# Eight-batch self-attention in raw Bass: five hand-scheduled engine programs with split fp32r operands and shared PSUM banks

A Trainium2 kernel in raw Bass, reviewed for correctness before it was run.

## The reference

~~~python
import numpy as np
import jax
import jax.numpy as jnp
def _softmax(x, axis=-1):
    return jax.nn.softmax(x, axis=axis)
def _gelu(x):
    return jax.nn.gelu(x, approximate=True)
def _silu(x):
    return jax.nn.silu(x)
def _sigmoid(x):
    return jax.nn.sigmoid(x)
def _layernorm(x, axis=-1, eps=1e-05):
    m = jnp.mean(x, axis=axis, keepdims=True)
    v = jnp.var(x, axis=axis, keepdims=True)
    return (x - m) / jnp.sqrt(v + eps)
def _scatter_add(tgt, idx, src, axis=0):
    return tgt.at[idx].add(src)
def _segment_sum(src, seg, n):
    return jax.ops.segment_sum(src, seg, n)
kernel_name = 'mk_conv_seq_d1_conv_nchw256_r2_e01132'
def setup_inputs(seed: int=0):
    np.random.seed(seed)
    _w = jnp.asarray
    def _rec_inputs():
        import jax
        import jax.numpy as jnp
        _gk = jax.random.key(seed)
        x = 7.22e-05 + 1 * jax.random.normal(jax.random.fold_in(_gk, 1), (8, 128, 32, 32), jnp.float32)
        return x
    x = _rec_inputs()
    def _L0_conv_setup():
        import jax, jax.numpy as jnp
        import numpy as np
        B, C, CI, H, W = (8, 128, 64, 32, 32)
        key = jax.random.key(seed)
        ks = jax.random.split(key, 8)
        s = 0.05
        return {'x': jax.random.normal(ks[0], (B, C, H, W), dtype=jnp.float32), 'Wq': jax.random.normal(ks[1], (CI, C), dtype=jnp.float32) * s, 'bq': jax.random.normal(ks[2], (CI,), dtype=jnp.float32) * s, 'Wk': jax.random.normal(ks[3], (CI, C), dtype=jnp.float32) * s, 'bk': jax.random.normal(ks[4], (CI,), dtype=jnp.float32) * s, 'Wv': jax.random.normal(ks[5], (C, C), dtype=jnp.float32) * s, 'bv': jax.random.normal(ks[6], (C,), dtype=jnp.float32) * s, 'gamma': jnp.zeros((1,), dtype=jnp.float32) + 0.5}
    _L0_conv_all = _L0_conv_setup()
    _L0_conv_in = {k: v for k, v in _L0_conv_all.items() if k in ('Wq', 'bq', 'Wk', 'bk', 'Wv', 'bv', 'gamma')}
    del _L0_conv_all
    return {'x': x, 'L0_conv_Wq': _L0_conv_in['Wq'], 'L0_conv_bq': _L0_conv_in['bq'], 'L0_conv_Wk': _L0_conv_in['Wk'], 'L0_conv_bk': _L0_conv_in['bk'], 'L0_conv_Wv': _L0_conv_in['Wv'], 'L0_conv_bv': _L0_conv_in['bv'], 'L0_conv_gamma': _L0_conv_in['gamma']}
def reference(x, L0_conv_Wq, L0_conv_bq, L0_conv_Wk, L0_conv_bk, L0_conv_Wv, L0_conv_bv, L0_conv_gamma):
    import jax
    import jax.numpy as jnp
    def _L0_conv_ref(x, Wq, bq, Wk, bk, Wv, bv, gamma):
        import jax, jax.numpy as jnp
        import numpy as np
        B, C, CI, H, W = (8, 128, 64, 32, 32)
        b, c, h, w = x.shape
        n = h * w
        xf = x.reshape(b, c, n)
        q = jnp.einsum('oc,bcn->bon', Wq, xf) + bq[None, :, None]
        k = jnp.einsum('oc,bcn->bon', Wk, xf) + bk[None, :, None]
        v = jnp.einsum('oc,bcn->bon', Wv, xf) + bv[None, :, None]
        attn = jnp.einsum('bci,bcj->bij', q, k)
        attn = jax.nn.softmax(attn, axis=-1)
        out = jnp.einsum('bcn,bmn->bcm', v, attn).reshape(b, c, h, w)
        return gamma * out + x
    def _gn(v, G=32, eps=1e-05):
        B_, C_, H_, W_ = v.shape
        g = v.reshape(B_, G, C_ // G, H_, W_)
        m = jnp.mean(g, axis=(2, 3, 4), keepdims=True)
        s = jnp.var(g, axis=(2, 3, 4), keepdims=True)
        return ((g - m) / jnp.sqrt(s + eps)).reshape(v.shape)
    def _ln_c(v, eps=1e-06):
        m = jnp.mean(v, axis=1, keepdims=True)
        s = jnp.var(v, axis=1, keepdims=True)
        return (v - m) / jnp.sqrt(s + eps)
    def _ln_t(v, eps=1e-05):
        m = jnp.mean(v, axis=-1, keepdims=True)
        s = jnp.var(v, axis=-1, keepdims=True)
        return (v - m) / jnp.sqrt(s + eps)
    def _to_tokens(v):
        B_, C_, H_, W_ = v.shape
        return v.reshape(B_, C_, H_ * W_).transpose(0, 2, 1)
    def _from_tokens(t, like):
        B_, C_, H_, W_ = like.shape
        return t.transpose(0, 2, 1).reshape(B_, C_, H_, W_)
    x = _L0_conv_ref(x, L0_conv_Wq, L0_conv_bq, L0_conv_Wk, L0_conv_bk, L0_conv_Wv, L0_conv_bv, L0_conv_gamma)
    return x
_drawn_inputs = setup_inputs
def setup_inputs(seed=0):
    import zlib
    import numpy as np
    out = dict(_drawn_inputs(seed))
    spreads = {}
    factors = {'L0_conv_bq': 4.162, 'L0_conv_bk': 8.0}
    for name, (base, spread) in spreads.items():
        noise = np.random.default_rng([zlib.crc32(name.encode()), seed]).standard_normal(out[name].shape)
        drawn = base * np.exp(spread * noise) if base else spread * noise
        out[name] = jnp.asarray(drawn.astype(out[name].dtype))
    for name, factor in factors.items():
        out[name] = (out[name] * factor).astype(out[name].dtype)
    return out
~~~

## The kernel

A first version; none has passed the check yet.

The kernel computes the attention block for eight images. Each batch has sixteen score/exponential/sum steps, and the next batch's projections, row maxima and output turns are slotted between them by the `JOBS` table. Accuracy close to fp32 comes from splitting q, k, the exponentials and v into an fp32r high part and a rest. The negated row maximum enters the score matmul as two extra contraction rows. All ordering uses counting semaphores whose wait values are computed from the batch index, and `job_before` derives which read-out a PSUM bank must wait for.

~~~python
from collections import namedtuple
from contextlib import ExitStack
import concourse.bass as bass
import concourse.mybir as mybir
BATCHES = 8
CHANNELS = 128
HEAD = 64
PIXELS = 32 * 32
TILE = 128
CHUNK = 512
CHUNKS = PIXELS // CHUNK
TILES = PIXELS // TILE
CHUNK_TILES = CHUNK // TILE
STEPS = CHUNKS * TILES
AHEAD = 2
RING = 4
VCOLS = 2 * CHANNELS + 2
MASK_ROWS = 2
IDENTITY_MADE = 2
SETUP_MADE = 14
WEIGHT_LOADS = 7
JOBS = {
    0: ["v0_next", "mx4"], 1: ["mx5"], 2: ["mx6"], 3: ["mx7"], 4: ["qk_next"], 5: ["mt1"],
    7: ["out_prev"], 8: ["v1_next"], 9: ["mx0_next"], 10: ["mx1_next"], 11: ["mx2_next"],
    12: ["mx3_next"], 13: ["mt0_next"], 14: ["out_this"],
}
PROLOGUE_JOBS = ["qk_next", "v0_next", "v1_next", "mx0_next", "mx1_next", "mx2_next", "mx3_next", "mt0_next"]
BANKS = {"qk": (0, 1), "v0": (0,), "v1": (0,), "mt0": (0,), "mt1": (0,), "out": (1,)}
def banks_of(job):
    return (0, 1) if job.startswith("mx") else BANKS[job.split("_")[0]]
def bank_order(bank, jobs):
    return [j for j in jobs if bank in banks_of(j)]
Batch = namedtuple("Batch", "pair parity")
def index(b):
    return 2 * b.pair + b.parity
def after(b):
    return Batch(b.pair, 1) if b.parity == 0 else Batch(b.pair + 1, 0)
def before(b):
    return Batch(b.pair, 0) if b.parity == 1 else Batch(b.pair - 1, 1)
def over_batches(engine, batch_body):
    batch_body(Batch(0, 0), False, True)
    with engine.Fori(0, BATCHES // 2 - 1) as pair:
        batch_body(Batch(pair, 1), True, True)
        batch_body(Batch(pair + 1, 0), True, True)
    batch_body(Batch(BATCHES // 2 - 1, 1), True, False)
def jobs_of(step, has_prev, has_next):
    return [j for j in JOBS.get(step, []) if (has_prev or j != "out_prev") and (has_next or not j.endswith("_next"))]
def wait(engine, semaphore, count):
    if isinstance(count, int) and count <= 0:
        return
    engine.wait_ge(semaphore, count)
def job_before(bank, job, b, has_prev, has_next):
    prologue = bank_order(bank, PROLOGUE_JOBS)
    if b is None:
        i = prologue.index(job)
        return (prologue[i - 1], None) if i else (None, None)
    order = bank_order(bank, [j for s in range(STEPS) for j in jobs_of(s, has_prev, has_next)])
    i = order.index(job)
    if i:
        return order[i - 1], b
    if not has_prev:
        return prologue[-1], None
    return bank_order(bank, [j for s in range(STEPS) for j in JOBS.get(s, [])])[-1], before(b)
def attention_program(nc, x, Wq, bq, Wk, bk, Wv, bv, gamma, out):
    fp32 = mybir.dt.float32
    fp32r = mybir.dt.float32r
    bf16 = mybir.dt.bfloat16
    ALU = mybir.AluOpType
    ACT = mybir.ActivationFunctionType
    AX = mybir.AxisListType
    x_dram = x.rearrange("b c h w -> b c (h w)")
    out_dram = out.rearrange("b c h w -> b c (h w)")
    with ExitStack() as ctx:
        def sbuf(name, shape, dtype):
            return ctx.enter_context(nc.sbuf_tensor(name, shape, dtype))
        def psum(name, shape, dtype):
            return ctx.enter_context(nc.psum_tensor(name, shape, dtype))
        def sem(name):
            return ctx.enter_context(nc.semaphore(name))
        identity = sbuf("identity", [128, 128], fp32)
        identity_r = sbuf("identity_r", [128, 128], fp32r)
        w_qk = sbuf("w_qk", [2 * HEAD, CHANNELS], fp32)
        w_v = sbuf("w_v", [CHANNELS, CHANNELS], fp32)
        w_qk_t = sbuf("w_qk_t", [CHANNELS, 2 * HEAD], fp32)
        w_v_t = sbuf("w_v_t", [CHANNELS, CHANNELS], fp32)
        b_qk = sbuf("b_qk", [2 * HEAD, 1], fp32)
        b_v = sbuf("b_v", [CHANNELS, 1], fp32)
        gamma_col = sbuf("gamma_col", [128, 1], fp32)
        gamma_bv = sbuf("gamma_bv", [128, 1], fp32)
        x_sb = sbuf("x_sb", [CHANNELS, 2, PIXELS], fp32)
        x_bias = sbuf("x_bias", [CHANNELS, 2, PIXELS], fp32)
        qk_hi = sbuf("qk_hi", [2 * HEAD, PIXELS], fp32r)
        qk_lo = sbuf("qk_lo", [2 * HEAD, PIXELS], fp32r)
        q_hihi = [sbuf(f"q_hihi{p}", [128, PIXELS], fp32r) for p in range(2)]
        k_hilo = [sbuf(f"k_hilo{p}", [128, PIXELS], fp32r) for p in range(2)]
        q_lomax = [sbuf(f"q_lomax{p}", [128, PIXELS], fp32r) for p in range(2)]
        k_hione = [sbuf(f"k_hione{p}", [128, PIXELS], fp32r) for p in range(2)]
        values = [sbuf(f"values{p}", [TILE, TILES, VCOLS], fp32r) for p in range(2)]
        values_b = [sbuf(f"values_b{p}", [TILE, TILES, CHANNELS + 2], bf16) for p in range(2)]
        neg_max = sbuf("neg_max", [TILE, TILES], fp32)
        neg_max_split = sbuf("neg_max_split", [TILE, 2, TILES], fp32r)
        weight = sbuf("weight", [TILE, RING, CHUNK], fp32)
        weight_hi = sbuf("weight_hi", [TILE, RING, CHUNK], fp32r)
        weight_lo = sbuf("weight_lo", [TILE, RING, CHUNK], bf16)
        low_sum = sbuf("low_sum", [TILE, CHUNK_TILES, CHANNELS], fp32)
        total = sbuf("total", [TILE, CHUNK_TILES, CHANNELS], fp32)
        one_over = sbuf("one_over", [TILE, CHUNK_TILES], fp32)
        scaled = sbuf("scaled", [TILE, CHUNK_TILES, CHANNELS], fp32)
        y_sb = sbuf("y_sb", [CHANNELS, CHUNKS, CHUNK], fp32)
        scores = psum("scores", [TILE, 2, CHUNK], fp32)
        sums = psum("sums", [TILE, CHUNK_TILES, CHUNK], fp32)
        work = psum("work", [128, 2 * CHUNK], fp32)
        weights_loaded = sem("weights_loaded")
        x_loaded = [sem(f"x_loaded{p}") for p in range(2)]
        spread_loaded = [sem(f"spread_loaded{p}") for p in range(2)]
        y_stored = [sem(f"y_stored{h}") for h in range(CHUNKS)]
        pool_setup = sem("pool_setup")
        x_bias_done = sem("x_bias_done")
        values_b_done = sem("values_b_done")
        scaled_done = sem("scaled_done")
        w_turned = sem("w_turned")
        qk_done = sem("qk_done")
        v_done = sem("v_done")
        mx_done = sem("mx_done")
        mt_done = sem("mt_done")
        scores_done = sem("scores_done")
        sums_step = sem("sums_step")
        sums_done = sem("sums_done")
        out_turned = sem("out_turned")
        qk_hi_done = sem("qk_hi_done")
        v_hi_done = sem("v_hi_done")
        weight_hi_done = sem("weight_hi_done")
        low_sum_done = sem("low_sum_done")
        max_rows_done = sem("max_rows_done")
        w_ready = sem("w_ready")
        qk_lo_done = sem("qk_lo_done")
        v_lo_done = sem("v_lo_done")
        neg_max_done = sem("neg_max_done")
        neg_max_hi_done = sem("neg_max_hi_done")
        neg_max_split_done = sem("neg_max_split_done")
        weight_lo_done = sem("weight_lo_done")
        sums_freed = sem("sums_freed")
        y_done = sem("y_done")
        block = ctx.enter_context(nc.Block())
        def bank(i):
            return work[:, i * CHUNK:(i + 1) * CHUNK]
        def chunk(h):
            return slice(h * CHUNK, (h + 1) * CHUNK)
        def tile(t):
            return slice(t * TILE, (t + 1) * TILE)
        @block.sync
        def _(sp):
            def image(dram, b):
                n = index(b)
                return dram[n] if isinstance(n, int) else dram[bass.ds(sp.snap(n), 1)].rearrange("b c n -> (b c) n")
            def x_of(b):
                return image(x_dram, b)
            def load_x(b, source):
                sp.dma_start(x_sb[:, b.parity], source).then_inc(x_loaded[b.parity], 16)
            def spread(b):
                p, done = b.parity, spread_loaded[b.parity]
                sp.wait_ge(qk_hi_done, CHUNKS * index(b) + CHUNKS)
                sp.dma_start(q_hihi[p][0:HEAD, :].bitcast(fp32), qk_hi[0:HEAD, :].bitcast(fp32)).then_inc(done, 16)
                sp.dma_start(k_hilo[p][0:HEAD, :].bitcast(fp32), qk_hi[HEAD:2 * HEAD, :].bitcast(fp32)).then_inc(done, 16)
                sp.dma_start(q_hihi[p][HEAD:2 * HEAD, :].bitcast(fp32), qk_hi[0:HEAD, :].bitcast(fp32)).then_inc(done, 16)
                sp.dma_start(k_hione[p][0:HEAD, :].bitcast(fp32), qk_hi[HEAD:2 * HEAD, :].bitcast(fp32)).then_inc(done, 16)
                sp.wait_ge(qk_lo_done, CHUNKS * index(b) + CHUNKS)
                sp.dma_start(k_hilo[p][HEAD:2 * HEAD, :].bitcast(fp32), qk_lo[HEAD:2 * HEAD, :].bitcast(fp32)).then_inc(done, 16)
                sp.dma_start(q_lomax[p][0:HEAD, :].bitcast(fp32), qk_lo[0:HEAD, :].bitcast(fp32)).then_inc(done, 16)
            def store_y(b, h):
                place = image(out_dram, b)
                sp.wait_ge(y_done, CHUNKS * index(b) + h + 1)
                sp.dma_start(place[:, chunk(h)], y_sb[:, h]).then_inc(y_stored[h], 16)
            def batch(b, has_prev, has_next, load):
                if load:
                    source = x_of(after(after(b)))
                    sp.wait_ge(values_b_done, CHUNKS * index(b) + CHUNKS)
                    load_x(after(after(b)), source)
                if has_next:
                    spread(after(b))
                if has_prev:
                    store_y(before(b), 1)
                store_y(b, 0)
            load_x(Batch(0, 0), x_of(Batch(0, 0)))
            sp.dma_start(b_qk[0:HEAD, :], bq.rearrange("(p a) -> p a", a=1)).then_inc(weights_loaded, 16)
            sp.dma_start(b_qk[HEAD:2 * HEAD, :], bk.rearrange("(p a) -> p a", a=1)).then_inc(weights_loaded, 16)
            sp.dma_start(b_v[:, :], bv.rearrange("(p a) -> p a", a=1)).then_inc(weights_loaded, 16)
            sp.dma_start(gamma_col[:, :], gamma.rearrange("(p a) -> p a", a=1).broadcast_to([128, 1])).then_inc(weights_loaded, 16)
            load_x(Batch(0, 1), x_of(Batch(0, 1)))
            spread(Batch(0, 0))
            batch(Batch(0, 0), False, True, True)
            with sp.Fori(0, BATCHES // 2 - 2) as pair:
                batch(Batch(pair, 1), True, True, True)
                batch(Batch(pair + 1, 0), True, True, True)
            batch(Batch(2, 1), True, True, True)
            batch(Batch(3, 0), True, True, False)
            batch(Batch(3, 1), True, False, False)
            store_y(Batch(3, 1), 1)
            for h in range(CHUNKS):
                sp.wait_ge(y_stored[h], 16 * BATCHES)
        @block.gpsimd
        def _(pool):
            pool.memset(identity[:, :], 0.0).then_inc(pool_setup, 1)
            pool.wait_ge(pool_setup, 1)
            pool.affine_select(out=identity[:, :], in_=identity[:, :], compare_op=ALU.not_equal, fill=1.0,
                               base=0, pattern=[[-1, 128]], channel_multiplier=1).then_inc(pool_setup, 1)
            pool.wait_ge(pool_setup, IDENTITY_MADE)
            pool.tensor_scalar(identity_r[:, :], identity[:, :], 0.0, 1.0, ALU.add, ALU.mult).then_inc(pool_setup, 1)
            made = IDENTITY_MADE + 1
            for p in range(2):
                pool.wait_ge(pool_setup, made)
                pool.memset(values[p][:, :, 2 * CHANNELS:VCOLS].bitcast(fp32), 1.0).then_inc(pool_setup, 1)
                pool.memset(values_b[p][:, :, CHANNELS:CHANNELS + 2], 1.0).then_inc(pool_setup, 1)
                pool.wait_ge(pool_setup, made + 2)
                pool.memset(q_lomax[p][HEAD:128, :].bitcast(fp32), 0.0).then_inc(pool_setup, 1)
                pool.memset(k_hione[p][HEAD:128, :].bitcast(fp32), 0.0).then_inc(pool_setup, 1)
                pool.wait_ge(pool_setup, made + 4)
                pool.memset(k_hione[p][HEAD:HEAD + MASK_ROWS, :].bitcast(fp32), 1.0).then_inc(pool_setup, 1)
                made += 5
            pool.wait_ge(pool_setup, made)
            pool.wait_ge(weights_loaded, 16 * WEIGHT_LOADS)
            pool.tensor_scalar(gamma_bv[:, :], b_v[:, :], gamma_col[:, :], 1.0, ALU.mult, ALU.mult).then_inc(pool_setup, 1)
            pool.wait_ge(pool_setup, SETUP_MADE)
            def add_bias(b):
                pool.wait_ge(x_loaded[b.parity], 16 * b.pair + 16)
                wait(pool, y_done, CHUNKS * (index(b) - 1))
                pool.tensor_scalar(x_bias[:, b.parity], x_sb[:, b.parity], gamma_bv[:, :], 1.0,
                                   ALU.add, ALU.mult).then_inc(x_bias_done, 1)
            def round_values(b, half):
                tiles = slice(half * CHUNK_TILES, (half + 1) * CHUNK_TILES)
                pool.wait_ge(v_hi_done, CHUNKS * index(b) + half + 1)
                pool.tensor_scalar(values_b[b.parity][:, tiles, 0:CHANNELS],
                                   values[b.parity][:, tiles, CHANNELS:2 * CHANNELS], 0.0, 1.0,
                                   ALU.add, ALU.mult).then_inc(values_b_done, 1)
            def scale(b, h):
                pool.wait_ge(sums_freed, CHUNKS * index(b) + h + 1)
                wait(pool, out_turned, CHUNKS * index(b) + h)
                for it in range(CHUNK_TILES):
                    last = pool.tensor_scalar(scaled[:, it], total[:, it], one_over[:, it:it + 1], gamma_col[:, :],
                                              ALU.mult, ALU.mult)
                last.then_inc(scaled_done, 1)
            def batch(b, has_prev, has_next):
                if has_next:
                    round_values(after(b), 0)
                if has_prev:
                    scale(before(b), 1)
                if has_next:
                    add_bias(after(b))
                    round_values(after(b), 1)
                scale(b, 0)
            add_bias(Batch(0, 0))
            round_values(Batch(0, 0), 0)
            round_values(Batch(0, 0), 1)
            for n in range(BATCHES):
                batch(Batch(n // 2, n % 2), n > 0, n < BATCHES - 1)
            scale(Batch(BATCHES // 2 - 1, 1), 1)
        @block.tensor
        def _(pe):
            pe.wait_ge(pool_setup, IDENTITY_MADE)
            pe.wait_ge(weights_loaded, 16 * WEIGHT_LOADS)
            pe.transpose(bank(0)[:, 0:128], w_qk[:, :], identity[:, :]).then_inc(w_turned, 1)
            pe.transpose(bank(1)[:, 0:128], w_v[:, :], identity[:, :]).then_inc(w_turned, 1)
            pe.wait_ge(w_ready, 2)
            def wait_read_out(bank_used, job, b):
                n = Batch(0, 0) if b is None else after(b)
                if job is None:
                    pe.wait_ge(w_ready, 2)
                elif job == "qk_next":
                    pe.wait_ge(qk_lo_done, CHUNKS * index(n) + bank_used + 1)
                elif job in ("v0_next", "v1_next"):
                    pe.wait_ge(v_lo_done, CHUNKS * index(n) + int(job[1]) + 1)
                elif job.startswith("mx"):
                    pe.wait_ge(neg_max_done, TILES * index(n if job.endswith("_next") else b) + int(job[2]) + 1)
                elif job.startswith("mt"):
                    pe.wait_ge(max_rows_done, CHUNKS * index(n if job.endswith("_next") else b) + int(job[2]) + 1)
                elif job == "out_prev":
                    pe.wait_ge(y_done, CHUNKS * index(b))
                elif job == "out_this":
                    pe.wait_ge(y_done, CHUNKS * index(b) + 1)
            def take_bank(i, job, b, flags):
                wait_read_out(i, *job_before(i, job, b, *flags))
            def project_qk(n, takes):
                pe.wait_ge(x_loaded[n.parity], 16 * n.pair + 16)
                for h in range(CHUNKS):
                    take_bank(h, "qk_next", *takes)
                    pe.matmul(bank(h), w_qk_t[:, :], x_sb[:, n.parity, chunk(h)], start=True, stop=True).then_inc(qk_done, 1)
            def project_v(n, half, takes):
                pe.wait_ge(x_loaded[n.parity], 16 * n.pair + 16)
                take_bank(0, f"v{half}_next", *takes)
                for t in range(CHUNK_TILES):
                    last = pe.matmul(bank(0)[:, tile(t)], x_sb[:, n.parity, tile(half * CHUNK_TILES + t)], w_v_t[:, :],
                                     start=True, stop=True)
                last.then_inc(v_done, 1)
            def max_scores(n, t, job, takes):
                p = n.parity
                pe.wait_ge(spread_loaded[p], 96 * n.pair + 96)
                for h in range(CHUNKS):
                    if h == 0 or job_before(0, job, takes[0], *takes[1]) != job_before(1, job, takes[0], *takes[1]):
                        take_bank(h, job, *takes)
                    last = pe.matmul(bank(h), q_hihi[p][:, tile(t)], k_hilo[p][:, chunk(h)], start=True, stop=True)
                last.then_inc(mx_done, 1)
            def turn_max(n, h, job, takes):
                pe.wait_ge(neg_max_split_done, CHUNKS * index(n) + h + 1)
                take_bank(0, job, *takes)
                for t in range(CHUNK_TILES):
                    last = pe.transpose(bank(0)[0:2, tile(t)].bitcast(fp32r), neg_max_split[:, :, h * CHUNK_TILES + t],
                                        identity_r[:, :])
                last.then_inc(mt_done, 1)
            def turn_out(n, h, job, takes):
                pe.wait_ge(scaled_done, CHUNKS * index(n) + h + 1)
                take_bank(1, job, *takes)
                for it in range(CHUNK_TILES):
                    last = pe.transpose(bank(1)[:, tile(it)], scaled[:, it], identity[:, :])
                last.then_inc(out_turned, 1)
            def do_job(job, b, n, takes):
                if job == "qk_next":
                    project_qk(n, takes)
                elif job in ("v0_next", "v1_next"):
                    project_v(n, int(job[1]), takes)
                elif job.startswith("mx"):
                    max_scores(n if job.endswith("_next") else b, int(job[2]), job, takes)
                elif job.startswith("mt"):
                    turn_max(n if job.endswith("_next") else b, int(job[2]), job, takes)
                elif job == "out_prev":
                    turn_out(before(b), 1, job, takes)
                elif job == "out_this":
                    turn_out(b, 0, job, takes)
            def score_tile(b, k):
                h, j, p = k // TILES, k % TILES, b.parity
                if k % TILES == 0:
                    pe.wait_ge(max_rows_done, CHUNKS * index(b) + h + 1)
                wait(pe, weight_hi_done, STEPS * index(b) + k - 1)
                pe.matmul(scores[:, k % 2], k_hilo[p][:, tile(j)], q_hihi[p][:, chunk(h)], start=True, stop=False)
                pe.matmul(scores[:, k % 2], k_hione[p][:, tile(j)], q_lomax[p][:, chunk(h)],
                          start=False, stop=True).then_inc(scores_done, 1)
            def weighted_sums(b, k):
                h, j, p, r = k // TILES, k % TILES, b.parity, k % RING
                g = STEPS * index(b) + k
                if j % CHUNK_TILES == 0 and h == 0:
                    half = j // CHUNK_TILES
                    pe.wait_ge(v_lo_done, CHUNKS * index(b) + half + 1)
                    pe.wait_ge(values_b_done, CHUNKS * index(b) + half + 1)
                pe.wait_ge(weight_hi_done, g + 1)
                if j == 0:
                    wait(pe, sums_freed, CHUNKS * index(b) + h)
                def hi(stop):
                    for it in range(CHUNK_TILES):
                        last = pe.matmul(sums[:, it, 0:VCOLS], weight_hi[:, r, tile(it)], values[p][:, j],
                                         start=(j == 0), stop=stop)
                    return last
                def lo():
                    pe.wait_ge(weight_lo_done, g + 1)
                    for it in range(CHUNK_TILES):
                        last = pe.matmul(sums[:, it, CHANNELS:VCOLS], weight_lo[:, r, tile(it)], values_b[p][:, j],
                                         start=False, stop=False)
                    return last
                if j < TILES - 1:
                    hi(False)
                    lo().then_inc(sums_step, 1)
                else:
                    lo().then_inc(sums_step, 1)
                    hi(True).then_inc(sums_done, 1)
            for job in PROLOGUE_JOBS:
                if job == "mt0_next":
                    pe.wait_ge(pool_setup, SETUP_MADE)
                do_job(job, None, Batch(0, 0), (None, (False, False)))
            for k in range(AHEAD):
                score_tile(Batch(0, 0), k)
            def batch(b, has_prev, has_next):
                for k in range(STEPS):
                    if k + AHEAD < STEPS:
                        score_tile(b, k + AHEAD)
                    elif has_next:
                        score_tile(after(b), k + AHEAD - STEPS)
                    for job in jobs_of(k, has_prev, has_next):
                        do_job(job, b, after(b), (b, (has_prev, has_next)))
                    weighted_sums(b, k)
            over_batches(pe, batch)
            last_batch = Batch(BATCHES // 2 - 1, 1)
            pe.wait_ge(scaled_done, CHUNKS * BATCHES)
            wait_read_out(1, "out_this", last_batch)
            for it in range(CHUNK_TILES):
                last = pe.transpose(bank(1)[:, tile(it)], scaled[:, it], identity[:, :])
            last.then_inc(out_turned, 1)
        @block.scalar
        def _(act):
            act.dma_start(w_qk[0:HEAD, :], Wq).then_inc(weights_loaded, 16)
            act.dma_start(w_qk[HEAD:2 * HEAD, :], Wk).then_inc(weights_loaded, 16)
            act.dma_start(w_v[:, :], Wv).then_inc(weights_loaded, 16)
            act.wait_ge(weights_loaded, 16 * WEIGHT_LOADS)
            def round_qk(n):
                for h in range(CHUNKS):
                    act.wait_ge(qk_done, CHUNKS * index(n) + h + 1)
                    if h == 0:
                        m = before(n)
                        if not isinstance(index(n), int) or index(n) > 0:
                            act.wait_ge(spread_loaded[m.parity], 96 * m.pair + 96)
                    act.activation(qk_hi[:, chunk(h)], bank(h), ACT.Identity, bias=b_qk[:, :]).then_inc(qk_hi_done, 1)
            def round_v(n, half):
                act.wait_ge(v_done, CHUNKS * index(n) + half + 1)
                wait(act, sums_step, STEPS * (index(n) - 1))
                act.activation(values[n.parity][:, half * CHUNK_TILES:(half + 1) * CHUNK_TILES, CHANNELS:2 * CHANNELS],
                               bank(0).rearrange("p (t c) -> p t c", c=CHANNELS), ACT.Copy).then_inc(v_hi_done, 1)
            def write_max_rows(n, h):
                act.wait_ge(mt_done, CHUNKS * index(n) + h + 1)
                done = act.activation(q_lomax[n.parity][HEAD:HEAD + MASK_ROWS, chunk(h)], bank(0)[0:2, :], ACT.Copy)
                done.then_inc(max_rows_done, 1)
            def do_job(job, b, n):
                if job == "qk_next":
                    round_qk(n)
                elif job in ("v0_next", "v1_next"):
                    round_v(n, int(job[1]))
                elif job.startswith("mt"):
                    write_max_rows(n if job.endswith("_next") else b, int(job[2]))
            def exponentials(b, k):
                g, r = STEPS * index(b) + k, k % RING
                act.wait_ge(scores_done, g + 1)
                wait(act, weight_lo_done, g - RING + 1)
                act.activation(weight[:, r], scores[:, k % 2], ACT.Exp)
                wait(act, sums_step, g - RING + 1)
                act.activation(weight_hi[:, r], scores[:, k % 2], ACT.Exp).then_inc(weight_hi_done, 1)
            def take_low_sum(b, h):
                c = CHUNKS * index(b) + h
                act.wait_ge(sums_done, c + 1)
                wait(act, sums_freed, c)
                act.activation(low_sum[:, :, :], sums[:, :, 0:CHANNELS], ACT.Copy).then_inc(low_sum_done, 1)
            for job in PROLOGUE_JOBS:
                if job == "mt0_next":
                    act.wait_ge(pool_setup, SETUP_MADE)
                do_job(job, None, Batch(0, 0))
            for k in range(AHEAD):
                exponentials(Batch(0, 0), k)
            def batch(b, has_prev, has_next):
                for k in range(STEPS):
                    if k == 0 and has_prev:
                        take_low_sum(before(b), 1)
                    if k == TILES:
                        take_low_sum(b, 0)
                    if k + AHEAD < STEPS:
                        exponentials(b, k + AHEAD)
                    elif has_next:
                        exponentials(after(b), k + AHEAD - STEPS)
                    for job in jobs_of(k, has_prev, has_next):
                        do_job(job, b, after(b))
            over_batches(act, batch)
            take_low_sum(Batch(BATCHES // 2 - 1, 1), 1)
        @block.vector
        def _(dve):
            for i, w in enumerate((w_qk_t, w_v_t)):
                dve.wait_ge(w_turned, i + 1)
                done = dve.tensor_copy(w[:, :], bank(i)[:, 0:128])
                done.then_inc(w_ready, 1)
            dve.wait_ge(weights_loaded, 16 * WEIGHT_LOADS)
            def rest_of_qk(n):
                for h in range(CHUNKS):
                    dve.wait_ge(qk_hi_done, CHUNKS * index(n) + h + 1)
                    done = dve.scalar_tensor_tensor(qk_lo[:, chunk(h)], bank(h), b_qk[:, :], qk_hi[:, chunk(h)],
                                                    ALU.add, ALU.subtract)
                    done.then_inc(qk_lo_done, 1)
            def rest_of_v(n, half):
                tiles = slice(half * CHUNK_TILES, (half + 1) * CHUNK_TILES)
                dve.wait_ge(v_hi_done, CHUNKS * index(n) + half + 1)
                done = dve.tensor_tensor(values[n.parity][:, tiles, 0:CHANNELS],
                                         bank(0).rearrange("p (t c) -> p t c", c=CHANNELS),
                                         values[n.parity][:, tiles, CHANNELS:2 * CHANNELS], ALU.subtract)
                done.then_inc(v_lo_done, 1)
            def maximum(n, t):
                dve.wait_ge(mx_done, TILES * index(n) + t + 1)
                done = dve.reduce_max(neg_max[:, t:t + 1], work[:, :], AX.X, negate=True)
                done.then_inc(neg_max_done, 1)
                if t % CHUNK_TILES == CHUNK_TILES - 1:
                    c = CHUNKS * index(n) + t // CHUNK_TILES
                    cols = slice(t + 1 - CHUNK_TILES, t + 1)
                    dve.wait_ge(neg_max_done, TILES * index(n) + t + 1)
                    wait(dve, mt_done, c - 1)
                    dve.tensor_copy(neg_max_split[:, 0, cols], neg_max[:, cols]).then_inc(neg_max_hi_done, 1)
                    dve.wait_ge(neg_max_hi_done, c + 1)
                    dve.tensor_tensor(neg_max_split[:, 1, cols], neg_max[:, cols], neg_max_split[:, 0, cols],
                                      ALU.subtract).then_inc(neg_max_split_done, 1)
            def finish(n, h):
                c = CHUNKS * index(n) + h
                dve.wait_ge(out_turned, c + 1)
                dve.wait_ge(x_bias_done, index(n) + 1)
                wait(dve, y_stored[h], 16 * index(n))
                done = dve.tensor_tensor(y_sb[:, h], bank(1), x_bias[:, n.parity, chunk(h)], ALU.add)
                done.then_inc(y_done, 1)
            def do_job(job, b, n):
                if job == "qk_next":
                    rest_of_qk(n)
                elif job in ("v0_next", "v1_next"):
                    rest_of_v(n, int(job[1]))
                elif job.startswith("mx"):
                    maximum(n if job.endswith("_next") else b, int(job[2]))
                elif job == "out_prev":
                    finish(before(b), 1)
                elif job == "out_this":
                    finish(b, 0)
            def low_weights(b, k):
                g, r = STEPS * index(b) + k, k % RING
                dve.wait_ge(weight_hi_done, g + 1)
                wait(dve, sums_step, g - RING + 1)
                dve.tensor_tensor(weight_lo[:, r], weight[:, r], weight_hi[:, r], ALU.subtract).then_inc(weight_lo_done, 1)
            def add_sums(b, h):
                c = CHUNKS * index(b) + h
                dve.wait_ge(low_sum_done, c + 1)
                wait(dve, scaled_done, c)
                dve.reciprocal(one_over[:, :], sums[:, :, 2 * CHANNELS])
                dve.tensor_tensor(total[:, :, :], sums[:, :, CHANNELS:2 * CHANNELS], low_sum[:, :, :],
                                  ALU.add).then_inc(sums_freed, 1)
            for job in PROLOGUE_JOBS:
                do_job(job, None, Batch(0, 0))
            low_weights(Batch(0, 0), 0)
            def batch(b, has_prev, has_next):
                for k in range(STEPS):
                    if k == 0 and has_prev:
                        add_sums(before(b), 1)
                    if k == TILES:
                        add_sums(b, 0)
                    if k + 1 < STEPS:
                        low_weights(b, k + 1)
                    elif has_next:
                        low_weights(after(b), 0)
                    for job in jobs_of(k, has_prev, has_next):
                        do_job(job, b, after(b))
            over_batches(dve, batch)
            last_batch = Batch(BATCHES // 2 - 1, 1)
            add_sums(last_batch, 1)
            finish(last_batch, 1)
_INS = ["x", "L0_conv_Wq", "L0_conv_bq", "L0_conv_Wk", "L0_conv_bk", "L0_conv_Wv", "L0_conv_bv", "L0_conv_gamma"]
_OUT = (BATCHES, CHANNELS, 32, 32)
def kernel(**inputs):
    import numpy as np
    import concourse.bacc as bacc
    from concourse.bass_utils import run_bass_kernel_spmd
    nc = bacc.Bacc("TRN2", target_bir_lowering=False, num_devices=1)
    arrays, args = {}, []
    for name in _INS:
        a = np.ascontiguousarray(inputs[name])
        arrays[f"in_{name}"] = a
        args.append(nc.dram_tensor(f"in_{name}", a.shape, mybir.dt.from_np(a.dtype), kind="ExternalInput").ap())
    args.append(nc.dram_tensor("out_0", _OUT, mybir.dt.float32, kind="ExternalOutput").ap())
    attention_program(nc, *args)
    result = run_bass_kernel_spmd(nc, [arrays], core_ids=[0])
    return result.results[0]["out_0"]
~~~

## The check

The check is the build for the chip, then a run in the instruction-level simulator with its race detector on. The run must end, and the outputs must be finite and agree with the reference within bounds. The ways it can end:

A. it passes
B. a data race: two accesses to the same memory (SBUF, PSUM or DRAM) that nothing orders, a PSUM bank conflict among them
C. a semaphore race: a wait that different increments can meet, or an increment or clear that is not ordered with a wait and can change what the wait sees
D. deadlock or hang: instructions wait on each other for ever, whether the build finds the cycle, the simulator stops, or the run times out
E. NaN or inf turns up in an output or on the way
F. wrong values: finite, but they differ from the reference by more than the check allows
G. a read of memory that was never written or still holds another tile's data, or an access out of bounds
H. the build refuses the kernel: no space, an operand or instruction that the hardware rules do not allow, or a check of the builder such as low-precision accumulation
I. the chip stops the program with an error

## The review, before the run

**Work banks 0 and 1.** These carry most of the risk, because six kinds of job share them.
- In the steady state bank 0 runs v0, mx4–7, qk, mt1, v1, mx0–3, mt0. Bank 1 runs mx4–7, qk, out_prev, mx0–3, out_this.
- `wait_read_out` gives the last reader's count for each job. `out_prev` waits `y_done` ≥ 2b, and `finish(before(b), 1)` is increment 2(b-1)+2 = 2b. `out_this` waits 2b+1.
- In the first batch, mx4 on bank 1 falls back to prologue `mx3_next`, so `neg_max_done` ≥ 4. In the last batch the filtered order is used. Both are right.
- The test `job_before(0, …) != job_before(1, …)` separates on the job names wherever the two differ, so it never compares register expressions.
- `v_lo_done` and `qk_lo_done` imply the ACT read as well, because DVE first waits on the matching hi semaphore.

**`sums_step` at j = 7.** It is raised after `lo()`, while `hi(True)` still reads `weight_hi[:, r]` and `values`.
- The exponential that reuses slot r, at g+4, also waits `scores_done` ≥ g+5. Its score matmul sits at PE step k+2, after that `hi(True)`.
- `round_v` also waits `v_done`, from a matmul later in PE order. Both reuses are safe.

**Score banks.** `wait(pe, weight_hi_done, STEPS * index(b) + k - 1)` means the exponentials of k-2 have finished with that bank. Safe.

**`sums` banks.** PE restarts at `sums_freed` ≥ 2b+h. DVE raises it after `low_sum_done`, so both readers have finished. `lo` goes before `hi(True)` on the last tile, so the group closes on the full 258 columns. By the Trainium skill's page "PSUM — Partial Sum Buffer", a start clears bits bank-wide; each `it` owns one bank, so groups do not disturb each other.

**Ring and SBUF reuse.**
- `weight` and `weight_hi` wait `weight_lo_done` ≥ g-3. `weight_lo` waits `sums_step` ≥ g-3.
- `neg_max_split` waits `mt_done` ≥ c-1, the same half one batch earlier.
- `qk_hi` waits for the previous spread, 6×16 = 96 per batch. `qk_lo` follows `qk_hi_done`.
- `x_sb` is reloaded after `values_b_done` ≥ 2b+2. On Pool this follows `add_bias(b)`, and it transitively follows both projections.
- `x_bias` waits `y_done` ≥ 2(n-1). `scaled` waits `out_turned` ≥ c. `total` and `one_over` wait `scaled_done` ≥ c. `y_sb` waits `y_stored`.

**Counts.** `pool_setup` reaches 2+1+5+5+1 = 14. Weight loads are 4+3 = 7. SP issues 2+6 = 8 x loads. The final PE wait of 16 on `scaled_done` matches 8×2. No shared DMA semaphore is raised for a later batch before its earlier waiters have passed.

**Deadlock.** At step 0, mx4 needs DVE `rest_of_v`, which needs ACT `round_v` after `exponentials(b, 2)`; PE has already issued that score. At step 8, `add_sums(b, 0)` needs PE step 7, whose `out_prev` needs Pool `scale(b-1, 1)`, freed at step 0. At step 14, `out_this` needs `scale(b, 0)`, freed at step 8. No cycle found.

**Initialisation and numerics.** Rows 66–127 of `q_lomax` and `k_hione` are zeroed, and the ones columns are set. Transposed max rows fill all 512 columns. The value bias is folded in as gamma·bv, valid because the weights sum to one. Dropped cross terms are second order.

**Space.** PSUM uses 2+4+2 = 8 banks. SBUF uses roughly 110 KiB per partition.

**Engine rules.** No Pool access touches PSUM. DVE never takes two PSUM tensors. VCOLS is even.

**Least trusted place.** The fp32r operands are partly filled through fp32 views: DMAs and memsets with `.bitcast(fp32)`. The DMAs copy already rounded bytes, and the memsets hold exact 0 and 1, so the values are right. A builder rule on fp32r producers could still object. The M = 2 strided fp32r transpose and the many register-valued waits inside `Fori` are the next build risks. The schedule also relies on in-order completion per engine, for example the first Exp, which has no increment.

Chances: A 64%, B 9%, C 2%, D 3%, E 2%, F 5%, G 2%, H 12%, I 1%.

Forecast: A

## The result

The version passed the check.

## Why

The version passed, and no earlier try or run with a part left out is shown. What follows comes from counting the code; each slip named below is reasoned and not run.

**Shared work banks.** Before a job writes bank 0 or 1, `take_bank` waits for the last reader of the job that used that bank before. `job_before` filters by `banks_of(job)`, so the two banks can get different predecessors. For example, `mx4` on bank 0 follows `v0_next`, while on bank 1 it follows `out_this` of the batch before, with `y_done` ≥ 2(b-1)+1. That is the increment of `finish(b-1, 0)`. One order for both banks would have made bank 1's wait name `v0_next`, which does not use that bank.

**Score banks.** Tile k uses bank k % 2, last used by tile k-2. `wait(pe, weight_hi_done, STEPS * index(b) + k - 1)` is the count reached when the second Exp of tile k-2 is done. One less would let PE write a bank that ACT is reading.

**Weight ring.** `weight_hi` slot r is rewritten at g+4, after `sums_step` ≥ g+1. At j = 7 that count rises on `lo()`, before `hi(True)` has read the slot. The gap is closed by `act.wait_ge(scores_done, g + 1)`, which for tile g+4 means `scores_done` ≥ g+5. PE issues that score at step k+2, after the `hi(True)` of step k. With `AHEAD` equal to `RING`, the score would come before those matmuls and the cover would be gone.

**Maximum rows.** At step 6 PE first runs `score_tile(b, 8)`, which waits for `max_rows_done` ≥ 2b+2. The rows come from `mt1`, placed at step 5, so PE has already issued the transposes that ACT needs. With `mt1` at step 6, `score_tile` would stand first and `turn_max` after it in PE's code. PE would then wait for ACT, and ACT, in `exponentials(b, 8)` ahead of its own `mt1` job, for a `scores_done` that PE could not reach. `mt0_next` at step 13 stands in the same relation to `score_tile(after(b), 0)` at step 14.

**Operand copies.** `spread(n)` overwrites the copies of batch n-2 after `qk_hi_done` ≥ 2n+2. PE projects q and k of n at step 4 of batch n-1. The last score of batch n-2, tile 15, was issued at step 13 of n-2, so the reads are over.

**Reloaded input.** Image b+2 is loaded after `values_b_done` ≥ 2b+2. Pool raises that after `add_bias(b)`, and its `v_hi_done` wait reaches back to PE's projections of b. Two first loads and six from the `batch` calls, four of them inside the `Fori`, make eight.

**Numbers.** The two score matmuls give k_hi·q_hi + k_lo·q_hi + k_hi·q_lo plus the shift. Only k_lo·q_lo is dropped. The maximum is taken without k_hi·q_lo, which is harmless because the same shift enters every key of a query and cancels in the division. The ones column takes in both weight parts, so the denominator belongs to the same weights as the numerator. `values_b` has 130 columns, which is the width of `sums[:, it, CHANNELS:VCOLS]`.

**Not settled.** The result does not show how much error margin remains, which waits have slack, or which operand rules the builder applied to the fp32r tensors filled through `.bitcast(fp32)`. It shows that the build accepted them.

## On a chip

The first Exp into `weight` carries no increment, so DVE relies on ACT finishing in order; the Trainium skill's page "PSUM — Partial Sum Buffer" calls the ScalarE queue strict FIFO, but nothing shown tests that write's visibility on silicon. How the chip rounds fp32r, and how far its Exp departs from the simulator's, is likewise not shown. Speed is not covered by the check at all.

## The review in hindsight

The forecast was right. The deciding step was setting `wait_read_out` counts against the actual order of `finish` increments, together with the `sums_step` passage. There the review saw that the increment comes before `hi(True)` and found the second wait, `scores_done` ≥ g+5, that covers it.

Two places were passed over. The review never names `score_tile`'s wait on `max_rows_done`, although moving `mt1` one step later would hang PE. Its deadlock paragraph samples steps 0, 8 and 14 only. It also does not say what protects `q_hihi`, `k_hilo`, `q_lomax` and `k_hione` when `spread` rewrites them two batches later. Both are safe by PE's program order.

One argument is looser than it reads: the predecessor test "never compares register expressions" because names differ. Where the names are equal, as for `mx5`, the tuple comparison goes on to the batch. It is harmless because both sides hold the same `b` object.

The fp32r views, named as least trusted, were accepted by the build.

## What to carry to other kernels

When a semaphore is raised before the last read it seems to cover, look for a second wait on the same path and check that the increment it waits for comes from, or reaches back to, a compute instruction or an explicit drain that the reading engine issues after that read, and that this engine completes its instructions in order. In a hand-placed schedule, list each engine's jobs in code order and check that any work of that same engine on which a wait depends, directly or through another engine, is issued before the wait. For banks shared by several jobs, work out the predecessor per bank, and treat the first and last batch as separate orders.
